# A change to a kernel

A Trainium2 kernel in raw Bass. Each change is traced through the code before it is run; then its result is given, and at the end why.

## The inputs

From the reference program:

~~~python
kernel_name = 'mk_decoder_preln_d1_seqx_r8_6795c0'
~~~

The reference program's inputs, by name, type and shape:

~~~text
x: float32 [128, 64, 128]
ctx_1024: float32 [128, 64, 128]
mask_BxS2_if1: int32 [128, 64]
L0_attn_Wq: float32 [128, 128]
L0_attn_Wk: float32 [128, 128]
L0_attn_Wv: float32 [128, 128]
L0_attn_Wo: float32 [128, 128]
L0_ffn_ln_scale: float32 [128]
L0_ffn_ln_bias: float32 [128]
L0_ffn_gate_w: float32 [8, 128]
L0_ffn_Wg: float32 [8, 128, 256]
L0_ffn_Wu: float32 [8, 128, 256]
L0_ffn_Wd: float32 [8, 256, 128]
L0_ffn_sWg: float32 [128, 256]
L0_ffn_sWu: float32 [128, 256]
L0_ffn_sWd: float32 [256, 128]
~~~

## The kernel

This version passes the check below. Parts that the changes do not touch are left out, as marked.

~~~python
import numpy as np
import concourse.bass as bass
from concourse import mybir
from contextlib import ExitStack
F32 = mybir.dt.float32
BF16 = mybir.dt.bfloat16
F32R = mybir.dt.float32r
I32 = mybir.dt.int32
ALU = mybir.AluOpType
ACT = mybir.ActivationFunctionType
AX = mybir.AxisListType.X
P = 128
SEQS, T, D = 128, 64, 128
# ... lines 14 to 17 left out
GT = 4
GROUPS = TILES // GT
GS = GT * P // T
GN = GT * P
R, C = 8, 2
NP = GS // 2
RH = R // 2
# ... lines 25 to 31 left out
E, INTER, TOP = 8, 256, 2
CH = INTER // P
LN_EPS, DEN_EPS, TOP_EPS = 1e-5, 1e-6, 1e-5
SCALE = DH ** -0.5
MASKED = -1e9 / SCALE
# ... lines 37 to 39 left out
EARLY = 11
PARTS = (EARLY, GROUPS - EARLY)
PART_TILES = [(TOP * GN * n + E * (P - 1)) // P for n in PARTS]
TILE_MAX = sum(PART_TILES)
PART_FIRST = (0, PART_TILES[0])
REGIONS = [GN * n + P for n in PARTS]
PART_SPARE = [m - TOP * GT * n for m, n in zip(PART_TILES, PARTS)]
PART_ROWS = [E * r + m * P for r, m in zip(REGIONS, PART_SPARE)]
PART_AT = (0, PART_ROWS[0])
EARLY_SUM, SUM_EVERY = PART_FIRST[1] + UNROLL - 1, 3
ROWS = sum(PART_ROWS)
ROW = D + 2
NOWHERE = 1 << 20
LAG = 6
E_RING = 6
# ... lines 55 to 66 stand in the diff
    c = np.zeros((P, CONST_N), np.float32)
    def part(name):
        return c[:, CONST_AT[name]:CONST_AT[name] + CONST[name]]
    p = np.arange(P)
    part("ident")[:] = np.eye(P)
    part("late")[:] = np.where((p % T)[:, None] < np.arange(T)[None, :], NEVER, 0.0)
    inv = np.float32(10000.0) ** (-np.arange(HALF, dtype=np.float32) / np.float32(HALF))
    ang = (p % T).astype(np.float32)[:, None] * inv[None, :].astype(np.float32)
    part("cos")[:] = np.cos(ang)
    part("turn")[:] = np.concatenate([-np.sin(ang), np.sin(ang)], axis=1)
    part("row")[:] = (p // DH % RH)[:, None] == np.arange(RH)[None, :]
    part("half")[:] = (p // T)[:, None] == np.arange(C)[None, :]
    part("order")[:] = np.arange(E, 0, -1)[None, :]
    part("before")[:] = p[:, None] < p[None, :]
# ... lines 81 to 86 stand in the diff
    return c
def on(g):
    return not isinstance(g, int) or 0 <= g < GROUPS
def since(g, first):
    return not isinstance(g, int) or g >= first
def decoder_block(nc, x, ctx, mask, wq, wk, wv, wo, ln_scale, ln_bias, gate_w, wg, wu, wd, swg, swu, swd,
                  consts, out):
    routed = nc.dram_tensor("routed", [ROWS, ROW], F32, kind="Internal").ap()
    mixed = nc.dram_tensor("mixed", [TOP * TOKENS, D], F32, kind="Internal").ap()
    with ExitStack() as stack:
        def sb(name, shape, dt=F32):
            room_of[name] = -(-nc.sbuf_base // SB_ALIGN) * SB_ALIGN
            return stack.enter_context(nc.sbuf_tensor(name, shape, dt))
# ... lines 100 to 104 left out
        banks = [pair[:, n * 512:(n + 1) * 512] for pair in (pair_x, pair_y) for n in range(2)]\
            + [stack.enter_context(nc.psum_tensor(f"bank{n}", [P, 512], F32)) for n in range(4, 8)]
        A_O, B_O, FRONT0, FRONT1 = 4, 5, 6, 7
        S_UP, S_O = ((0, 1), (2, 3)), (4, 5)
        F_UP, F_HT, F_X, F_O = (0, 1), (3, 4), (2, 6), (5, 7)
        X = sb("X", [P, TILES, D])
        xfT = sb("xfT", [P, TOKENS])
        con = sb("con", [P, CONST_N])
        wqkvT = sb("wqkvT", [P, 3 * D])
        woT = sb("woT", [P, D])
        gateT = sb("gateT", [P, E])
        gate_sum = sb("gate_sum", [P, E])
        lnp = sb("lnp", [P, 2])
        shared_up_w = sb("shared_up_w", [P, 2, INTER])
        shared_down_w = sb("shared_down_w", [P, CH, D])
        before = sb("before", [P, P], BF16)
# ... lines 121 to 126 stand in the diff
        def const(name):
            return con[:, CONST_AT[name]:CONST_AT[name] + CONST[name]]
        ident, late, cos, turn, row, halves, order = (
            const(n) for n in ("ident", "late", "cos", "turn", "row", "half", "order"))
# ... lines 131 to 134 left out
        a_xn = sb("a_xn", [P, GT, D])
        a_xnT = sb("a_xnT", [P, GN])
        qk = sb("qk", [P, GT * 2 * D])
        rot = sb("rot", [P, GT * 2 * D])
        phi = sb("phi", [P, GT * 2 * D])
# ... lines 140 to 142 left out
        Vblk = sb("Vblk", [P, 2, GS, R, C, E9])
        Qblk = sb("Qblk", [P, RING, 2, RH, T])
        Am = sb("Am", [P, 2, 2, 2, RH, T])
        a_rec = sb("a_rec", [P, 2, R * C])
        a_y = sb("a_y", [P, GT, D])
# ... lines 148 to 151 left out
        b_nm = sb("b_nm", [P, GT])
        b_xn = sb("b_xn", [P, GT, D])
        ctxP = sb("ctxP", [P, GT, D])
        ctxD = sb("ctxD", [P, GS, D])
# ... lines 156 to 162 stand in the diff
        Ex = sb("Ex", [P, 2, 2, 2, RH, T])
        ExT = sb("ExT", [P, 2, 2, R // 2, C, T])
        b_rec = sb("b_rec", [P, 2, R * C])
        c_stat = sb("c_stat", [P, GT, 6])
        c_mv = sb("c_mv", [P, GT, 2])
# ... lines 168 to 174 stand in the diff
        c_pick = sb("c_pick", [P, TOP, GT, E])
        c_sel = sb("c_sel", [P, GT, E], BF16)
        c_m = sb("c_m", [P, GT])
        c_best = sb("c_best", [P, TOP + 1, GT])
        c_pos = sb("c_pos", [P, GT, E])
        c_hit = sb("c_hit", [P, TOP + 1, GT, E])
        c_e = c_hit[:, TOP]
        c_idx = sb("c_idx", [P, 2, GT, TOP], I32)
        c_place = sb("c_place", [P, GT, TOP])
        c_base = sb("c_base", [P, len(PARTS) * E])
        pad = sb("pad", [P, ROW])
        tick = sb("tick", [P, 2])
        t_cnt = sb("t_cnt", [1, len(PARTS) * E])
        t_int = sb("t_int", [1, len(PARTS) * E], I32)
        t_nt = sb("t_nt", [1, len(PARTS) * E])
        t_sq = sb("t_sq", [1, len(PARTS), E, E])
        t_end = sb("t_end", [1, len(PARTS) * E])
        t_ge = Kblk[0:1].rearrange("p m s r n -> p (m s r n)")[:, 0:TILE_MAX * E].rearrange("p (n e) -> p n e", e=E)
        t_e = sb("t_e", [1, TILE_MAX])
        t_st = sb("t_st", [1, TILE_MAX])
        t_pad = sb("t_pad", [1, len(PARTS) * E], I32)
        t_expert = sb("t_expert", [1, TILE_MAX], I32)
        t_row = sb("t_row", [1, TILE_MAX], I32)
# ... lines 198 to 205 left out
        f_x = in_room_of("ExT", "f_x", [P, UNROLL, ROW], F32)
# ... lines 207 to 214 left out
        f_y = in_room_of("Ex", "f_y", [P, UNROLL, D], F32)
        y_in = Cblk[:].rearrange("p m b i c r q e -> p (m b i c r q e)")
        y_in2 = Kblk[:].rearrange("p m s r n -> p (m s r n)")
        names = """w_in x_in0 x_in1 x_in2 con_in s_in m_in ffw_in set_z set_ps set_cp set_ps2 set_d
            a_st a_ag a_pw a_rsd a_xnd a_xnT_ps a_xnTd a_qk_ps a_qkd a_v_ps a_vd a_r2 a_r1 a_mn a_ex a_ph
            a_qT_ps a_kT_ps a_qb a_qb0 a_s a_am a_av a_rc a_yd a_yT_ps a_yTd a_o a_x1
# ... lines 221 to 233 stand in the diff
        block = stack.enter_context(nc.Block())
        tok = x.rearrange("(t s) k d -> (s k) t d", s=2)
        tok_out = out.rearrange("(t s) k d -> (s k) t d", s=2)
        ctx_v = ctx.rearrange("b k d -> k b d")
        ctx_p = ctx.rearrange("(t s) k d -> (s k) t d", s=2)
        mixed_v = mixed.rearrange("(o t p) d -> o p t d", o=TOP, p=P)
        def group(i):
            return bass.ds(i * GT, GT)
# ... lines 242 to 244 left out
        def pair_before(g, j):
            return (g, j - 1) if j else (g - 1, NP - 1)
# ... lines 247 to 250 left out
        def shared_of(s, k):
            return (s - SHARED_FROM) * GS + k - 2 if isinstance(s, int) else -GS
        def routed_slots(slot):
            for n in range(TILE_MAX + LAG):
                slot(*divmod(n, UNROLL))
# ... lines 256 to 261 left out
        def _(sp):
            sp.dma_start(X[:, 0:GT, :], tok[:, 0:GT, :]).then_inc(S["x_in0"], 16)
            sp.dma_start(con[:, :], consts).then_inc(S["con_in"], 16)
# ... lines 265 to 270 left out
            def load_ctx(j):
                sp.dma_start(ctxP[:, :, :], ctx_p[:, group(j), :]).then_inc(S["b_in"], 16)
                for half in range(2):
                    sp.dma_start(ctxD[half * T:(half + 1) * T, :, :],
                                 ctx_v[:, bass.ds(j * GS, GS), :]).then_inc(S["b_in"], 16)
                sp.dma_start(maskB[:, :], mask[bass.ds(j * GS, GS), :].rearrange("b k -> (b k)")
                             .rearrange("(o n) -> o n", o=1).to_broadcast([P, GN])).then_inc(S["b_in"], 16)
# ... lines 278 to 286 left out
            sp.wait_ge(S["set_d"], SET_DVE)
# ... lines 288 to 291 left out
            with sp.Fori(1, GROUPS) as j:
                sp.wait_ge(S["con_in"], 16)
# ... lines 294 to 297 left out
            sp.wait_ge(S["a_s"], NP * GROUPS)
            sp.wait_ge(S["b_s"], NP * GROUPS)
# ... lines 300 to 304 left out
            def pad_lists(part):
                for e in range(E):
                    first = PART_AT[part] + e * REGIONS[part]
                    n = part * E + e
                    at = sp.value_load(t_pad[0:1, n:n + 1], min_val=first, max_val=first + REGIONS[part] - P)
                    sp.dma_start(routed[bass.ds(at, P), :], pad[:, :]).then_inc(S["t_padded"], 16)
            def load_tile(n):
                t, u = divmod(n, UNROLL)
                at = sp.value_load(t_row[0:1, n:n + 1], min_val=0, max_val=ROWS - P)
                if t:
                    sp.wait_ge(f_out[u], 16 * t)
                sp.dma_start(f_x[:, u, :], routed[bass.ds(at, P), :]).then_inc(f_in[u], 16)
# ... lines 317 to 325 left out
                sp.wait_ge(S["y_sum"], i + 1)
                sp.dma_start(tok_out[:, group(i), :], X[:, group(i), :]).then_inc(S["y_st"], 16)
            sp.wait_ge(S["t_ch"], 1)
            pad_lists(0)
# ... lines 330 to 337 stand in the diff
            for n in range(UNROLL, TILE_MAX):
                if n == PART_FIRST[1]:
                    sp.wait_ge(S["t_padded"], 16 * E * len(PARTS))
                load_tile(n)
# ... lines 342 to 344 left out
                i, rest = divmod(n - EARLY_SUM, SUM_EVERY)
# ... lines 346 to 349 left out
            for i in range((TILE_MAX - 1 - EARLY_SUM) // SUM_EVERY - 2, EARLY):
                store(i)
            for u in range(UNROLL):
                sp.wait_ge(f_out[u], 16 * turns_of(u, TILE_MAX))
# ... lines 354 to 357 left out
        def _(pe):
            pe.wait_ge(S["con_in"], 16)
# ... lines 360 to 362 left out
            pe.transpose(banks[1][:, 0:E], b_xn[0:E, 0, :], ident[0:E, 0:E]).then_inc(S["set_ps"], 1)
            pe.wait_ge(S["set_z"], 1)
            pe.wait_ge(S["set_d"], SET_DVE)
# ... lines 366 to 405 left out
            def a_q_T(f, h, c):
# ... lines 407 to 412 left out
                else:
                    pe.wait_ge(S["a_vd"], C * f + C)
                turned_T(FRONT1, 0).then_inc(S["a_qT_ps"], 1)
            def a_k_T(f, h, d):
                pe.wait_ge(S["a_r1"], f + 1)
                pe.wait_ge(S["a_r2"], 2 * f + 2)
                if on(d):
                    pe.wait_ge(S["c_read"], d + 1)
                elif on(h):
                    pe.wait_ge(S["a_yTd"], h + 1)
                turned_T(FRONT0, 1).then_inc(S["a_kT_ps"], 1)
            def a_mask_first(a, j):
                if j == 0:
                    pe.wait_ge(S["a_qb0"], a + 1)
                else:
                    pe.wait_ge(S["a_qb"], (NP - 1) * a + j)
                if j == 0:
                    pe.wait_ge(S["a_ph"], 2 * a + 2)
                if since(a, 2) and not (isinstance(a, int) and NP * (a - 2) + j < 2):
                    pe.wait_ge(S["b_eTd"], NP * (a - 2) + j - 1)
                elif not (isinstance(a, int) and a == 0 and j == 0):
                    pe.wait_ge(S["a_am"], NP * a + j)
                for i in range(2):
                    half = slice(i * T, (i + 1) * T)
                    pe.matmul(banks[i][:, :].rearrange("p (r n) -> p r n", n=T), never[half].rearrange("p c n -> p (c n)"),
                              query[half, :].rearrange("p (o n) -> p o n", o=1).to_broadcast([T, 2 * RH, T]),
                              start=True, stop=False)
            def b_scores_ready(b, j):
                pe.wait_ge(S["b_kb"], NP * b + j + 1)
                if j == 0:
                    pe.wait_ge(S["b_qcd"], b + 1)
# ... lines 444 to 469 stand in the diff
                    for q in range(2 * C):
                        if on(b):
                            ins_b = quarter_scores(2, Qt, Kblk, j, s, q, 1 - q % C, par)
# ... lines 473 to 476 left out
            def a_values(a, j, par):
                pe.wait_ge(S["a_am"], NP * a + j + 1)
                if j == NP // 2:
                    pe.wait_ge(S["a_yd"], 2 * a + 1)
                elif j == 0:
                    if not since(a, 1):
                        pe.wait_ge(S["set_cp"], 3)
                    pe.wait_ge(S["a_vd"], C * a + C)
                    if since(a, 1):
                        pe.wait_ge(S["a_yd"], 2 * a)
                num = banks[A_O][:, j % 2 * H * E9:(j % 2 + 1) * H * E9]\
                    .rearrange("p (i c r e) -> p i c r e", i=2, c=C, e=E9)
# ... lines 489 to 503 left out
            def a_out(h, f):
                if on(f):
                    pe.wait_ge(S["a_vd"], C * f + C)
# ... lines 507 to 529 left out
            def b_probs_T(b, j, a, a_j):
                pe.wait_ge(S["b_e"], NP * b + j + 1)
                if on(a):
                    pe.wait_ge(S["a_am"], NP * a + a_j + 1)
                else:
                    pe.wait_ge(S["b_eTd"], NP * b + j)
                for s in range(2):
                    for rp in range(R // 2):
                        ins = pe.transpose(banks[s][:, rp * P:(rp + 1) * P],
                                           Ex[:, j % 2, rp // 2, s, rp % 2 * 2:rp % 2 * 2 + 2, :]
                                           .rearrange("p r n -> p (r n)"), ident)
                ins.then_inc(S["b_eT_ps"], 1)
            def b_values(b, j, par):
                pe.wait_ge(S["b_eTd"], NP * b + j + 1)
                if j == NP // 2:
                    pe.wait_ge(S["b_yd"], 2 * b + 1)
                elif j == 0:
                    pe.wait_ge(S["b_cb"], 4 * b + 4)
                    if since(b, 1):
                        pe.wait_ge(S["b_yd"], 2 * b)
                for n in range(R):
                    i, c, r = n // RH, n // 2 % C, n % 2
                    at = j % 2 * H * E9 + n * 2 * E9
                    for s, q in QUARTERS:
                        ins = pe.matmul(banks[B_O][s * T + q:s * T + q + TQ, at:at + 2 * E9],
                                        ExT[:, j % 2, s, 2 * i + r, 1 - c, q:q + TQ],
                                        Cblk[:, par, 2 * j + s, i, c, r, :, :].rearrange("p q e -> p (q e)"),
                                        start=True, stop=True)
                ins.then_inc(S["b_av"], 1)
            def c_norm_T(c, h, par):
                pe.wait_ge(S["c_xf"], GT * c + GT)
# ... lines 561 to 567 stand in the diff
                    pe.wait_ge(S["a_ph"], 2 * f + 2)
                elif on(d):
                    pe.wait_ge(S["c_read"], d + 1)
                pe.wait_ge(S["c_xfTd"], c + 1)
# ... lines 572 to 575 left out
            def c_positions(d, h):
# ... lines 577 to 582 left out
                for t in range(GT - 1):
                    later = GT - 1 - t
                    pe.matmul(bank[:, (t + 1) * E:GT * E], ones[:, :],
                              c_sel[:, t:t + 1, :].to_broadcast([P, later, E]), start=False, stop=False,
# ... lines 587 to 590 left out
                ins.then_inc(S["c_ps"], 1)
            def s_up(i):
                if i == 0:
# ... lines 594 to 596 left out
                    pe.wait_ge(S["b_eTd"], NP * GROUPS)
# ... lines 598 to 618 left out
            def step(s, par):
                f, a, h, b, c, d = s + 1, s, s - 1, s - 2, s - 3, s - BEHIND
                odd = 1 - par
# ... lines 622 to 633 left out
                if on(b - 1):
                    b_values(b - 1, 3, odd)
# ... lines 636 to 648 left out
                shared(s, 2)
                scores(a, b, 2, par)
                shared(s, 3)
                if on(a):
# ... lines 653 to 665 stand in the diff
                shared(s, 5)
                shared(s, 6)
                if on(b):
                    b_values(b, 1, par)
# ... lines 670 to 678 left out
                shared(s, 7)
                if on(h):
                    b_norm_T(h, f)
            def shared(s, k):
                i = shared_of(s, k)
                if i in range(GROUPS):
                    s_up(i)
                if i in range(1, GROUPS + 1):
                    s_down(i - 1)
# ... lines 688 to 692 left out
            def tile_T(t, u):
# ... lines 694 to 697 left out
                pe.transpose(banks[F_X[n % 2]][:, 0:P], f_x[:, u, 0:D], ident).then_inc(S["f_xT_ps"], 1)
# ... lines 699 to 729 left out
            def slot(t, u):
# ... lines 731 to 744 left out
        def _(act):
            act.wait_ge(S["set_ps"], 1)
            act.copy(wqkvT[:, :], banks[0][:, 0:3 * D]).then_inc(S["set_cp"], 1)
            act.copy(woT[:, :], banks[0][:, 3 * D:4 * D]).then_inc(S["set_cp"], 1)
            act.wait_ge(S["set_ps2"], 1)
            act.mul(gate_sum[:, :], banks[1][:, E:2 * E], -1.0).then_inc(S["set_cp"], 1)
            def normalise(i, src, rs, nm, dst, s_rs, s_xn):
                act.wait_ge(s_rs, i + 1)
                for t in range(GT):
                    act.activation(dst(t), src(t), ACT.Identity, bias=nm[:, t:t + 1], scale=rs[:, t:t + 1]).then_inc(s_xn, 1)
            def x_tile(i):
                return lambda t: X[:, bass.ds(i * GT + t, 1), :].rearrange("p o d -> p (o d)")
# ... lines 757 to 760 left out
            def a_norm_evac(f):
                act.wait_ge(S["a_xnT_ps"], f + 1)
                act.copy(a_xnT[:, :], banks[FRONT0][:, :]).then_inc(S["a_xnTd"], 1)
            def a_qk_evac(f):
                if since(f, 1):
                    act.wait_ge(S["a_ph"], 2 * f)
                for m, bank in enumerate((FRONT1, FRONT0)):
                    act.wait_ge(S["a_qk_ps"], 2 * f + m + 1)
                    act.copy(qk[:, m * GN:(m + 1) * GN], banks[bank][:, :]).then_inc(S["a_qkd"], 1)
            def a_v_evac(f, par):
                if since(f, 2):
                    act.wait_ge(S["a_av"], NP * (f - 1))
                else:
                    act.wait_ge(S["set_z"], SET_ZERO)
# ... lines 775 to 787 left out
            def a_out_evac(h):
                act.wait_ge(S["a_yT_ps"], h + 1)
                act.copy(a_yT[:, :], banks[FRONT0][:, :]).then_inc(S["a_yTd"], 1)
            def a_mask(a, j):
                act.wait_ge(S["a_s"], NP * a + j + 1)
                if since(a, 1) or j >= 2:
                    act.wait_ge(S["a_av"], NP * a + j - 1)
                act.activation(Am[:, j % 2].rearrange("p i s r n -> p (i s r n)"), pair_x[:, :], ACT.Relu)\
                    .then_inc(S["a_am"], 1)
            def b_context(h, par, i):
                act.wait_ge(S["b_in"], B_LOADS * 16 * (h + 1))
                if since(h, 2):
                    act.wait_ge(S["b_av"], NP * (h - 1))
# ... lines 801 to 805 left out
            def b_norm(h):
                if since(h, 1):
                    act.wait_ge(S["b_qT_ps"], h)
                normalise(h, x_tile(h), b_rs, b_nm, lambda t: b_xn[:, t, :], S["b_rsd"], S["b_xnd"])
            def b_norm_evac(h, par):
                act.wait_ge(S["b_qT_ps"], h + 1)
                if since(h, 2):
                    act.wait_ge(S["b_s"], NP * (h - 1))
                act.copy(Qt[:, par, :], banks[FRONT1][:, :]).then_inc(S["b_qcd"], 1)
            def b_exp(b, j):
                act.wait_ge(S["b_sb"], NP * b + j + 1)
                probs = Ex[:, j % 2].rearrange("p i s r n -> p (i s r n)")
                act.activation(probs, probs, ACT.Exp, scale=SCALE).then_inc(S["b_e"], 1)
            def b_probs_evac(b, j):
                act.wait_ge(S["b_eT_ps"], NP * b + j + 1)
                if since(b, 1) or j >= 2:
# ... lines 822 to 836 stand in the diff
                    act.activation(c_e[:, t, :], c_p[:, t, :], ACT.Exp, scale=-1.0, bias=c_min[:, 0, t:t + 1]).then_inc(S["c_ex"], 1)
            def s_high(i):
                if i >= 2:
                    act.wait_ge(S["s_up"], CH * (i - 1))
# ... lines 841 to 843 left out
                act.copy(s_x_hi[:, i % 2, :], xfT[:, i * GN:(i + 1) * GN]).then_inc(S["s_xh"], 1)
# ... lines 845 to 850 left out
            def step(s, par):
                e, f, a, h, b, c, d = s + 2, s + 1, s, s - 1, s - 2, s - 3, s - BEHIND
                odd = 1 - par
# ... lines 854 to 939 left out
            def tile_T_evac(t, u):
# ... lines 941 to 944 left out
                act.copy(f_xT_hi[:, u % 3, :], banks[F_X[n % 2]][:, 0:P]).then_inc(S["f_xTd"], 1)
# ... lines 946 to 948 left out
            def tile_end(t, u):
                act.wait_ge(S["f_dn"], t * UNROLL + u + 1)
                act.activation(f_y[:, u, :], banks[F_O[(t * UNROLL + u) % 2]][:, 0:D], ACT.Copy, scale=f_x[:, u, D:D + 1]).then_inc(S["f_yd"], 1)
            def slot(t, u):
# ... lines 953 to 961 left out
        def _(pool):
# ... lines 963 to 973 left out
            def rsqrt(i, mv, rs, nm, s_ag, s_pw, s_rs, s_xn):
# ... lines 975 to 977 left out
                pool.tensor_tensor(rs[:, :], mv[:, :, 1], epsilon[:, :], ALU.add).then_inc(s_pw, 1)
                pool.tensor_tensor(nm[:, :], mv[:, :, 0], minus_one[:, :], ALU.mult).then_inc(s_pw, 1)
# ... lines 980 to 982 left out
                pool.tensor_tensor(nm[:, :], nm[:, :], rs[:, :], ALU.mult).then_inc(s_rs, 1)
            def c_variance(c):
                pool.wait_ge(S["c_rsd"], c + 1)
                pool.tensor_tensor(c_rs2[:, :], c_mv[:, :, 1], c_rs[:, :], ALU.mult).then_inc(S["c_v1"], 1)
                pool.wait_ge(S["c_v1"], c + 1)
                pool.tensor_tensor(c_rs2[:, :], c_rs2[:, :], c_rs[:, :], ALU.mult).then_inc(S["c_v2"], 1)
                pool.wait_ge(S["c_v2"], c + 1)
                pool.tensor_tensor(c_rs2[:, :], c_rs2[:, :], epsilon[:, :], ALU.add).then_inc(S["c_ve2"], 1)
# ... lines 991 to 995 left out
            def a_block(g, j, par):
                if j == 1:
                    pool.wait_ge(S["a_ph"], 2 * g + 1)
                if since(g, 1):
                    pool.wait_ge(S["a_s"], NP * (g - 1) + j + 1)
                build(Qblk, qT[:, par, :], j).then_inc(S["a_qb"], 1)
            def b_block(g, j, par):
                if j == 0:
                    pool.wait_ge(S["b_cTd"], g + 1)
                if since(g, 1):
                    pool.wait_ge(S["b_s"], NP * (g - 1) + j + 1)
                build(Kblk, ctxT[:, par, :], j).then_inc(S["b_kb"], 1)
            def a_rope(f):
                pool.wait_ge(S["a_qkd"], 2 * f + 2)
                if since(f, 1):
                    pool.wait_ge(S["a_kT_ps"], f)
                src = qk[:, :].rearrange("p (n s f) -> p n s f", s=2, f=HALF)
                dst = phi[:, :].rearrange("p (n s f) -> p n s f", s=2, f=HALF)
                for half in range(2):
                    pool.tensor_tensor(dst[:, :, half, :], src[:, :, 1 - half, :],
                                       turn[:, half * HALF:(half + 1) * HALF].rearrange("p (o f) -> p o f", o=1)
                                       .to_broadcast([P, GT * 2 * H, HALF]),
                                       ALU.mult).then_inc(S["a_r2"], 1)
            def c_destination(d, par):
                pool.wait_ge(S["c_cp"], d + 1)
                if since(d, 1):
# ... lines 1022 to 1028 stand in the diff
            def c_scatter(d, par, k):
                if k == 0:
                    pool.wait_ge(S["c_idxd"], d + 1)
                    pool.wait_ge(S["c_put"], d + 1)
                    pool.wait_ge(S["c_ch"], C_STEPS * d + C_STEPS)
                    if since(d, 1):
                        pool.wait_ge(S["c_tick"], d)
# ... lines 1036 to 1043 stand in the diff
                pool.wait_ge(S["a_vd"], C * GROUPS)
                pool.tensor_copy(shared_up_hi[:, :, :], shared_up_w[:, :, :]).then_inc(S["w_hi"], 1)
                pool.wait_ge(S["w_hi"], 1)
                pool.tensor_tensor(shared_up_lo[:, :, :], shared_up_w[:, :, :], shared_up_hi[:, :, :], ALU.subtract)\
# ... lines 1048 to 1054 left out
            def values_of_a(a, j):
                if a in range(GROUPS):
                    pool.wait_ge(S["a_av"], NP * a + j + 1)
            def values_of_b(b, j):
                if b in range(GROUPS):
                    pool.wait_ge(S["b_av"], NP * b + j + 1)
            def step(s, par):
                e, f, a, h, b, c, d = s + 2, s + 1, s, s - 1, s - 2, s - 3, s - BEHIND
# ... lines 1063 to 1069 stand in the diff
                    a_block(a, 2, par)
                if sent:
                    values_of_b(b - 1, 2)
                    c_scatter(d - 1, odd, 4)
                if on(e) and (not s_before(s, -1)):
                    rsqrt(e, a_mv, a_rs, a_nm, S['a_ag'], S['a_pw'], S['a_rsd'], S['a_xnd'])
# ... lines 1076 to 1089 stand in the diff
                    c_destination(d, par)
                    for k in range(GT * TOP):
                        c_scatter(d, par, k)
                if on(a):
                    a_block(a, 3, par)
                if on(h):
                    b_block(h, 0, odd)
                    b_block(h, 1, odd)
                    b_block(h, 2, odd)
# ... lines 1099 to 1109 left out
                if not s_is_last(s) and on(d):
                    values_of_a(a, 2)
                    c_scatter(d, par, 0)
                if on(f):
                    a_block(f, 1, odd)
                if s_is_last(s):
# ... lines 1116 to 1122 stand in the diff
            for m in range(2):
                for c in range(C):
                    mark = halves[:, c:c + 1].rearrange("p (a o) -> p a o", o=1)
                    pool.tensor_copy(Vblk[:, m, :, :, c, DH], mark.to_broadcast([P, GS, R]))
                    for q in range(2):
                        mark = halves[:, q:q + 1].rearrange("p (a o) -> p a o", o=1)
                        ins = pool.tensor_copy(Cblk[:, m, :, :, c, :, q, DH],
                                               mark.rearrange("p (b i) r -> p b i r", i=1).to_broadcast([P, GS, 2, RH // 2]))
            ins.then_inc(S["set_z"], 1)
            steps(step)
            def tile_scatter(t, u):
                pool.wait_ge(S["f_yd"], t * UNROLL + u + 1)
                pool.indirect_dma_start(mixed[:, :],
                                        bass.IndirectOffsetOnAxis(ap=f_x[:, u, D + 1:D + 2].bitcast(I32), axis=0),
                                        f_y[:, u, :], None, bounds_check=TOP * TOKENS - 1, oob_is_err=False)\
                    .then_inc(f_out[u], 16)
            def slot(t, u):
# ... lines 1140 to 1142 left out
            routed_slots(slot)
        @block.vector
        def _(dve):
# ... lines 1146 to 1153 left out
            def x_tile(i):
                return lambda t: X[:, bass.ds(i * GT + t, 1), :].rearrange("p o d -> p (o d)")
            def a_statistics(f):
                dve.wait_ge(S["x_in2" if since(f, X_FIRST // GT) else "x_in1" if f else "x_in0"], 16)
# ... lines 1158 to 1165 left out
            def a_feature(f, par):
                dve.wait_ge(S["a_ex"], f + 1)
                if since(f, 2):
                    dve.wait_ge(S["a_qb"], (NP - 1) * (f - 1))
                    dve.wait_ge(S["a_s"], NP * (f - 1))
# ... lines 1171 to 1173 left out
            def a_first_block(f, par):
                dve.wait_ge(S["a_ph"], 2 * f + 1)
                if since(f, 1):
                    dve.wait_ge(S["a_s"], NP * (f - 1) + 1)
# ... lines 1178 to 1181 left out
            def a_divide(g, m):
                dve.wait_ge(S["a_av"], NP * g + (m + 1) * (NP // 2))
# ... lines 1184 to 1188 left out
                dve.scalar_tensor_tensor(a_y[:, 2 * m:2 * m + 2, :].rearrange("p t (n e) -> p t n e", e=DH),
                                         a_rec[:, :, :].rearrange("p t (n o) -> p t n o", o=1).to_broadcast([P, 2, H, DH]),
                                         1.0 / DEN_EPS, num[:, :, :, 0:DH], ALU.min, ALU.mult).then_inc(S["a_yd"], 1)
# ... lines 1192 to 1199 left out
            def b_context(h, par):
                dve.wait_ge(S["b_cT_ps"], h + 1)
                dve.wait_ge(S["b_in"], B_LOADS * 16 * (h + 1))
                if since(h, 2):
                    dve.wait_ge(S["b_s"], NP * (h - 1))
                dve.scalar_tensor_tensor(ctxT[:, par, :], maskB[:, :], 0.0, banks[FRONT1][:, :], ALU.not_equal, ALU.mult)\
                    .then_inc(S["b_cTd"], 1)
            def b_shift(b, j):
                dve.wait_ge(S["b_s"], NP * b + j + 1)
                scores = pair_y[:, :].rearrange("p (r n) -> p r n", n=T)
                dve.tensor_reduce(mx[:, j % 2, :], scores, AX, ALU.max).then_inc(S["b_mx"], 1)
                dve.wait_ge(S["b_mx"], NP * b + j + 1)
                if since(b, 1) or j >= 2:
                    dve.wait_ge(S["b_eT_ps"], NP * b + j - 1)
# ... lines 1214 to 1216 left out
            def b_divide(g, m):
                dve.wait_ge(S["b_av"], NP * g + (m + 1) * (NP // 2))
# ... lines 1219 to 1222 left out
                dve.tensor_tensor(quotient, quotient,
                                  b_rec[:, :, :].rearrange("p t (n o) -> p t n o", o=1).to_broadcast([P, 2, H, DH]),
                                  ALU.mult).then_inc(S["b_qt"], 1)
                dve.wait_ge(S["b_qt"], 2 * g + m + 1)
                xs = X[:, bass.ds(g * GT + 2 * m, 2), :].rearrange("p t (n e) -> p t n e", e=DH)
                dve.tensor_tensor(xs, xs, quotient, ALU.add).then_inc(S["b_yd"], 1)
# ... lines 1229 to 1236 left out
            def c_chain(c):
                def chain(ins, n):
                    ins.then_inc(S["c_ch"], 1)
                    dve.wait_ge(S["c_ch"], C_STEPS * c + n)
                return chain
            hit = c_hit[:, 0, :, :]
            def c_softmax(c):
                chain = c_chain(c)
# ... lines 1245 to 1250 left out
            def c_pick_of(src, n, chain, at):
                chain(dve.tensor_tensor(hit, src, per_token(c_min[:, n, :]), ALU.is_equal), at)
                chain(dve.tensor_tensor(hit, hit, per_expert(order), ALU.mult), at + 1)
                chain(dve.tensor_reduce(c_m[:, :], hit, AX, ALU.max), at + 2)
                chain(dve.tensor_tensor(c_pick[:, n, :, :], per_expert(order), per_token(c_m[:, :]), ALU.is_equal), at + 3)
            def c_first(d):
                chain = c_chain(d)
                c_pick_of(c_p[:, :, :], 0, chain, 4)
                chain(dve.scalar_tensor_tensor(c_t[:, :, :], c_pick[:, 0, :, :], TAKEN, c_p[:, :, :], ALU.mult, ALU.add), 8)
            def c_second(d):
                chain = c_chain(d)
                chain(dve.tensor_reduce(c_min[:, 1, :], c_t[:, :, :], AX, ALU.min), 9)
                c_pick_of(c_t[:, :, :], 1, chain, 10)
                dve.tensor_tensor(c_sel[:, :, :], c_pick[:, 0, :, :], c_pick[:, 1, :, :], ALU.add).then_inc(S["c_seld"], 1)
            def c_weights(d, par):
                chain = c_chain(d)
                dve.wait_ge(S["c_ex"], GT * d + GT)
                dve.wait_ge(S["c_idxd"], min(d + 1, GROUPS - 1))
                chain(dve.tensor_tensor(c_hit[:, 0:TOP, :, :], c_pick[:, :, :, :],
                                        c_e[:, :, :].rearrange("p (o t) e -> p o t e", o=1).to_broadcast([P, TOP, GT, E]),
                                        ALU.mult), 14)
                chain(dve.tensor_reduce(c_best[:, :, :], c_hit[:, :, :, :], AX, ALU.add), 15)
# ... lines 1273 to 1279 stand in the diff
                dve.wait_ge(S["c_ps"], d + 1)
                bank = banks[FRONT0]
                lists = int(d >= EARLY) * E
                base = c_base[:, lists:lists + E]
                dve.tensor_tensor(c_pos[:, :, :], bank[:, 0:GT * E].rearrange("p (t e) -> p t e", e=E),
                                  per_expert(base), ALU.add).then_inc(S["c_posd"], 1)
                dve.wait_ge(S["c_posd"], d + 1)
                dve.tensor_tensor(base, base, bank[:, GT * E:(GT + 1) * E], ALU.add).then_inc(S["c_read"], 1)
                dve.tensor_tensor(c_hit[:, 0:TOP, :, :], c_pick[:, :, :, :],
                                  c_pos[:, :, :].rearrange("p (o t) e -> p o t e", o=1).to_broadcast([P, TOP, GT, E]),
                                  ALU.mult).then_inc(S["c_hitd"], 1)
                dve.wait_ge(S["c_hitd"], d + 1)
                dve.tensor_reduce(c_idx[:, par, :, :].rearrange("p t n -> p n t"), c_hit[:, 0:TOP, :, :], AX, ALU.max)\
                    .then_inc(S["c_idxd"], 1)
            links = [0]
            def link(ins):
                links[0] += 1
                ins.then_inc(S["t_ch"], 1)
                dve.wait_ge(S["t_ch"], links[0])
            by_list = [1, len(PARTS), E, E]
            def tiles_per_expert():
                dve.wait_ge(S["c_read"], GROUPS)
                link(dve.tensor_copy(t_pad[:, :], c_base[0:1, :]))
                link(dve.tensor_tensor(t_cnt[:, :], c_base[0:1, :], const("region")[0:1, :], ALU.subtract))
                link(dve.tensor_scalar(t_int[:, :], t_cnt[:, :], float(P - 1), None, ALU.add))
                link(dve.tensor_scalar(t_int[:, :], t_int[:, :], TILE_BITS, None, ALU.arith_shift_right))
                link(dve.tensor_copy(t_nt[:, :], t_int[:, :]))
                upto = const("upto")[0:1, :].rearrange("p (o a b) -> p o a b", o=1, b=E)
                link(dve.tensor_tensor(t_sq[:, :, :, :], upto.to_broadcast(by_list),
                                       t_nt[:, :].rearrange("p (n o e) -> p n o e", n=len(PARTS), o=1).to_broadcast(by_list),
                                       ALU.mult))
                link(dve.tensor_reduce(t_end[:, :].rearrange("p (n a) -> p n a", n=len(PARTS)), t_sq[:, :, :, :], AX, ALU.add))
            def tiles(stage):
                for part, (first, count) in enumerate(zip(PART_FIRST, PART_TILES)):
# ... lines 1314 to 1326 left out
                        link(dve.tensor_tensor(t_st[:, here], const("tile_row")[0:1, here], t_st[:, here], ALU.subtract))
# ... lines 1328 to 1348 left out
            def step(s, par):
                e, f, a, h, b, c, d = s + 2, s + 1, s, s - 1, s - 2, s - 3, s - BEHIND
                odd = 1 - par
# ... lines 1352 to 1455 left out
            dve.wait_ge(S["set_z"], 2)
            dve.memset(pad[:, D + 1:D + 2].bitcast(I32), NOWHERE).then_inc(S["set_d"], 1)
            dve.wait_ge(S["con_in"], 16)
            dve.tensor_copy(before[:, :], const("before")).then_inc(S["set_d"], 1)
# ... lines 1460 to 1465 stand in the diff
            dve.wait_ge(S["set_ps"], 1)
            dve.tensor_scalar(gateT[:, :], banks[1][:, 0:E], lnp[:, 0:1], None, ALU.mult).then_inc(S["set_d"], 1)
            dve.tensor_scalar(rot[:, P:P + E], banks[1][:, 0:E], lnp[:, 1:2], None, ALU.mult).then_inc(S["set_d"], 1)
            dve.wait_ge(S["set_cp"], 3)
            steps(step)
            def tile_low(t, u):
                n = t * UNROLL + u
                dve.wait_ge(S["f_xTd"], n + 1)
                if since(t, 1) or u >= 3:
# ... lines 1475 to 1477 left out
            def hidden(t, u):
                dve.wait_ge(S["f_si"], t * UNROLL + u + 1)
                dve.tensor_tensor(f_h[:, u % 3, :], f_sg[:, u % 3, :], banks[F_UP[(t * UNROLL + u) % 2]][:, INTER:2 * INTER],
                                  ALU.mult).then_inc(S["f_hd"], 1)
# ... lines 1482 to 1484 left out
            def mixed_sum(i, o):
                u = i % Y_RING
                xs = X[:, group(i), :].rearrange("p t d -> p (t d)")
                if o == 0:
                    dve.wait_ge(y_ld[u], 32 * (i // Y_RING + 1))
                    dve.tensor_tensor(xs, xs, y_in[:, u * GN:(u + 1) * GN], ALU.add).then_inc(S["y_ad"], 1)
                else:
                    dve.wait_ge(S["y_ad"], i + 1)
                    dve.tensor_tensor(xs, xs, y_in2[:, u * GN:(u + 1) * GN], ALU.add).then_inc(S["y_sum"], 1)
            def slot(t, u):
# ... lines 1495 to 1526 left out
~~~

## The check

Each version is built for the chip and then run in the instruction-level simulator with its race detector on. The run must end, and the outputs must be finite and agree with the reference within bounds. A version can fail by a data race, a semaphore race, a deadlock, NaN or inf, wrong values, a read of memory that it has not written, or a refusal by the build. The simulator fills memory that was never written with NaN and refuses most reads of bytes that still belong to an earlier tile.

## Change 1, to the kernel above

~~~diff
--- before.py
+++ after.py
@@ -55,12 +55,13 @@
 TILE_BITS = 7
 C_STEPS = 19
 X_FIRST = 4 * GT
+ROW_SLOTS = 3
 B_LOADS = 4
-SET_ZERO, SET_DVE = 9, 8
+SET_ZERO, SET_DVE = 9, 9
 Y_RING = 4
 SB_ALIGN = 32
 CONST = {"ident": P, "late": T, "cos": HALF, "turn": C * HALF, "row": RH, "half": C, "order": E, "before": P,
-         "region": len(PARTS) * E, "place": GT * TOP, "upto": E * E, "tile": TILE_MAX, "tile_row": TILE_MAX}
+         "region": len(PARTS) * E, "place": GT * TOP, "upto": E * E, "share": C, "tile": TILE_MAX, "tile_row": TILE_MAX}
 CONST_AT = dict(zip(CONST, np.cumsum([0, *CONST.values()])[:-1].tolist()))
 CONST_N = sum(CONST.values())
 def shape_constants():
@@ -81,6 +82,7 @@
     part("region")[:] = np.concatenate([at + np.arange(E) * r for at, r in zip(PART_AT, REGIONS)])[None, :]
     n = np.arange(GT * TOP)
     part("place")[:] = p[:, None] + (n // TOP * P + n % TOP * TOKENS)[None, :]
+    part("share")[:] = np.where((p % C)[:, None] == np.arange(C)[None, :], MASKED, 0.0)
     part("upto")[:] = np.tril(np.ones((E, E))).reshape(1, -1)
     part("tile")[:] = np.concatenate([np.arange(m) for m in PART_TILES])[None, :]
     part("tile_row")[:] = np.concatenate([at // P + np.arange(m) for at, m in zip(PART_AT, PART_TILES)])[None, :]
@@ -121,6 +123,7 @@
         ones = sb("ones", [P, P], BF16)
         never = sb("never", [P, C, T], BF16)
         query = sb("query", [P, T], BF16)
+        couple = sb("couple", [P, T // 2], BF16)
         minus_half = sb("minus_half", [P, GT])
         epsilon = sb("epsilon", [P, GT])
         minus_one = sb("minus_one", [P, GT])
@@ -156,7 +159,7 @@
         maskB = sb("maskB", [P, GN], I32)
         ctxT = sb("ctxT", [P, 2, GN])
         mask_rows = sb("mask_rows", [P, SEQS // T, T], I32)
-        bias = sb("bias", [P, SEQS // T, T], BF16)
+        bias = sb("bias", [P, SEQS // T, C, T], BF16)
         Kblk = sb("Kblk", [P, RING, 2, RH, T])
         Cblk = sb("Cblk", [P, 2, GS, 2, C, RH // 2, 2, E9])
         mx = sb("mx", [P, 2, 2 * R])
@@ -168,7 +171,7 @@
         c_rs = sb("c_rs", [P, GT])
         c_nm = sb("c_nm", [P, GT])
         c_rs2 = sb("c_rs2", [P, GT])
-        c_row = sb("c_row", [P, 2, GT, TOP, ROW])
+        c_row = sb("c_row", [P, ROW_SLOTS, GT, TOP, ROW])
         c_p = sb("c_p", [P, GT, E])
         c_t = sb("c_t", [P, GT, E])
         c_min = sb("c_min", [P, TOP, GT])
@@ -221,13 +224,13 @@
             b_st b_ag b_pw b_rsd b_xnd b_qT_ps b_qcd b_in b_cT_ps b_cTd b_bi b_kb b_cb b_s b_mx b_sb
             b_e b_eT_ps b_eTd b_av b_rc b_qt b_yd
             c_st c_ag c_pw c_rsd c_xf c_cp c_v1 c_v2 c_ve2 c_rsd2 c_xfT_ps c_xfTd c_lg_ps c_ch c_ex c_seld
-            c_ps c_posd c_hitd c_read c_idxd c_put c_next c_tick c_sc0 c_sc1
+            c_ps c_posd c_hitd c_read c_idxd c_put c_next c_tick c_sc0 c_sc1 c_sc2
             t_ch t_done t_spare t_padded
             s_xh s_xl s_up s_si s_hd s_dn s_ac
             f_xT_ps f_xTd f_xTl w_hi w_lo f_up f_si f_hd f_hT_ps f_hTd f_dn f_yd
             y_ad y_sum y_st""".split()
         S = {n: stack.enter_context(nc.semaphore(n)) for n in names}
-        c_sc = [S["c_sc0"], S["c_sc1"]]
+        c_sc = [S["c_sc0"], S["c_sc1"], S["c_sc2"]]
         f_in = [stack.enter_context(nc.semaphore(f"f_in{u}")) for u in range(UNROLL)]
         f_out = [stack.enter_context(nc.semaphore(f"f_out{u}")) for u in range(UNROLL)]
         y_ld = [stack.enter_context(nc.semaphore(f"y_ld{u}")) for u in range(Y_RING)]
@@ -330,8 +333,8 @@
             sp.wait_ge(S["t_done"], 1)
             sp.wait_ge(S["t_padded"], 16 * E)
             sp.wait_ge(S["t_spare"], 16 * len(PARTS))
-            for m in range(2):
-                sp.wait_ge(c_sc[m], 16 * GT * TOP * (GROUPS // 2))
+            for m in range(ROW_SLOTS):
+                sp.wait_ge(c_sc[m], 16 * GT * TOP * len(range(m, GROUPS, ROW_SLOTS)))
             for n in range(UNROLL):
                 load_tile(n)
             pad_lists(1)
@@ -444,26 +447,26 @@
                     pe.wait_ge(S["b_bi"], 1)
                 if not (isinstance(b, int) and b == 0 and j == 0):
                     pe.wait_ge(S["b_sb"], NP * b + j)
-            def b_mask_of(b, j, s):
-                n, row = divmod(GS * b + 2 * j + s, T)
+            def b_mask_of(b, j):
+                n, row = divmod(GS * b + 2 * j, T)
                 for i in range(2):
                     half = slice(i * T, (i + 1) * T)
-                    pe.matmul(banks[2 + i][:, s * RH * T:(s + 1) * RH * T].rearrange("p (r n) -> p r n", r=RH),
-                              query[half, row:row + 1].to_broadcast([T, P]),
-                              bias[half, n:n + 1, :].to_broadcast([T, RH, T]), start=True, stop=False)
+                    pe.matmul(banks[2 + i][:, :].rearrange("p (s r n) -> p s r n", s=2, r=RH),
+                              couple[half, row // 2:row // 2 + 1].to_broadcast([T, P]),
+                              bias[half, n, :, :].rearrange("p s (r n) -> p s r n", r=1).to_broadcast([T, 2, RH, T]),
+                              start=True, stop=False)
             def quarter_scores(first_bank, stationary, moving, j, s, q, half, par):
                 rows = slice(q * DH * RH, (q + 1) * DH * RH)
                 return pe.matmul(banks[first_bank + q // C][half * T:(half + 1) * T, s * RH * T:(s + 1) * RH * T],
                                  stationary[rows, par, (2 * j + s) * T:(2 * j + s + 1) * T], moving[rows, j, s, :, :],
-                                 start=False, stop=(s == 1 or first_bank == 2))
+                                 start=False, stop=(s == 1))
             def scores(a, b, j, par):
                 if on(a):
                     a_mask_first(a, j)
                 if on(b):
                     b_scores_ready(b, j)
+                    b_mask_of(b, j)
                 for s in range(2):
-                    if on(b):
-                        b_mask_of(b, j, s)
                     for q in range(2 * C):
                         if on(a):
                             ins_a = quarter_scores(0, Kt, Qblk, j, s, q, q % C, par)
@@ -561,7 +564,7 @@
                 if on(h):
                     pe.wait_ge(S["a_x1"], h + 1)
                 for t in range(GT):
-                    ins = pe.transpose(banks[FRONT1][:, t * P:(t + 1) * P], c_row[:, par, t, 0, 0:D], ident)
+                    ins = pe.transpose(banks[FRONT1][:, t * P:(t + 1) * P], c_row[:, c % ROW_SLOTS, t, 0, 0:D], ident)
                 ins.then_inc(S["c_xfT_ps"], 1)
             def c_logits(c, f, d):
                 if on(f):
@@ -653,13 +656,14 @@
                     a_values(a, 1, par)
                 if not s_is_last(s) and on(d):
                     c_positions(d, h)
+                if on(b):
+                    b_values(b, 0, par)
+                if on(f):
+                    a_k_T(f, h, d)
+                shared(s, 4)
                 if on(c):
                     c_norm_T(c, h, odd)
-                if on(f):
-                    a_k_T(f, h, d)
-                shared(s, 4)
-                if on(b):
-                    b_values(b, 0, par)
+                if on(b):
                     b_probs_T(b, 1, a, 2)
                 if on(f):
                     a_q_T(f, h, c)
@@ -822,15 +826,16 @@
                     act.wait_ge(S["b_av"], NP * b + j - 1)
                 act.copy(ExT[:, j % 2].rearrange("p s r c q -> p (s r c q)"), pair_x[:, :]).then_inc(S["b_eTd"], 1)
             def c_norm(c, par):
-                if since(c, 2):
-                    act.wait_ge(c_sc[par], 16 * TOP * GT // 2 * (c - par))
-                normalise(c, x_tile(c), c_rs, c_nm, lambda t: c_row[:, par, t, 0, 0:D], S["c_rsd"], S["c_xf"])
+                slot = c % ROW_SLOTS
+                if since(c, ROW_SLOTS):
+                    act.wait_ge(c_sc[slot], 16 * TOP * GT * (c // ROW_SLOTS))
+                normalise(c, x_tile(c), c_rs, c_nm, lambda t: c_row[:, slot, t, 0, 0:D], S["c_rsd"], S["c_xf"])
             def c_norm_evac(c, par):
                 act.wait_ge(S["c_xfT_ps"], c + 1)
                 act.copy(xfT[:, c * GN:(c + 1) * GN], banks[FRONT1][:, :]).then_inc(S["c_xfTd"], 1)
             def c_second_row(c, par):
                 act.wait_ge(S["c_xf"], GT * c + GT)
-                act.copy(c_row[:, par, :, 1, 0:D], c_row[:, par, :, 0, 0:D]).then_inc(S["c_cp"], 1)
+                act.copy(c_row[:, c % ROW_SLOTS, :, 1, 0:D], c_row[:, c % ROW_SLOTS, :, 0, 0:D]).then_inc(S["c_cp"], 1)
             def c_exp(c):
                 act.wait_ge(S["c_ch"], C_STEPS * c + 3)
                 for t in range(GT):
@@ -1022,7 +1027,7 @@
                     pool.wait_ge(S["c_next"], d)
                 else:
                     pool.wait_ge(S["set_d"], SET_DVE)
-                pool.tensor_copy(c_row[:, par, :, :, D + 1:ROW].bitcast(I32).rearrange("p t n o -> p t (n o)"),
+                pool.tensor_copy(c_row[:, d % ROW_SLOTS, :, :, D + 1:ROW].bitcast(I32).rearrange("p t n o -> p t (n o)"),
                                  c_place[:, :, :]).then_inc(S["c_put"], 1)
                 pool.wait_ge(S["c_put"], d + 1)
                 pool.tensor_scalar(c_place[:, :, :], c_place[:, :, :], float(GN), None, ALU.add).then_inc(S["c_next"], 1)
@@ -1036,8 +1041,8 @@
                     carry_wait(1).then_inc(S["c_tick"], 1)
                 t, n = divmod(k, TOP)
                 pool.indirect_dma_start(routed[:, :], bass.IndirectOffsetOnAxis(ap=c_idx[:, par, t, n:n + 1], axis=0),
-                                        c_row[:, par, t, n, :], None, bounds_check=ROWS - 1, oob_is_err=False)\
-                    .then_inc(c_sc[par], 16)
+                                        c_row[:, d % ROW_SLOTS, t, n, :], None, bounds_check=ROWS - 1, oob_is_err=False)\
+                    .then_inc(c_sc[d % ROW_SLOTS], 16)
             def split_shared_weights():
                 pool.wait_ge(S["s_in"], 3 * 16)
                 pool.wait_ge(S["a_xnT_ps"], GROUPS)
@@ -1063,7 +1068,7 @@
                 odd = 1 - par
                 sent = on(d - 1) and not s_is_last(s - 1)
                 if sent:
-                    values_of_a(a - 1, NP - 1)
+                    values_of_a(a - 1, 3)
                     for k in range(1, 4):
                         c_scatter(d - 1, odd, k)
                 if on(a):
@@ -1076,14 +1081,17 @@
                 if s_is_last(s):
                     for n in range(0, 3):
                         split_weights(n)
+                if on(f):
+                    a_rope(f)
                 if sent:
                     values_of_b(b - 1, 3)
-                    for k in range(5, GT * TOP):
-                        c_scatter(d - 1, odd, k)
-                if on(f):
-                    a_rope(f)
+                    c_scatter(d - 1, odd, 5)
                 if on(c):
                     rsqrt(c, c_mv, c_rs, c_nm, S['c_ag'], S['c_pw'], S['c_rsd'], S['c_xf'])
+                if sent:
+                    values_of_a(a, 0)
+                    for k in range(6, GT * TOP):
+                        c_scatter(d - 1, odd, k)
                 if on(b):
                     b_block(b, 3, par)
                 if s_is_last(s):
@@ -1116,7 +1124,11 @@
                     for n in range(6, 8):
                         split_weights(n)
             pool.wait_ge(S["m_in"], 2 * 16)
-            pool.tensor_scalar(bias[:, :, :], mask_rows[:, :, :], 0.0, MASKED, ALU.is_equal, ALU.mult).then_inc(S["b_bi"], 1)
+            pool.wait_ge(S["con_in"], 16)
+            share = const("share")
+            for n in range(C):
+                ins = pool.tensor_scalar(bias[:, :, n, :], mask_rows[:, :, :], 0.0, share[:, n:n + 1], ALU.is_equal, ALU.mult)
+            ins.then_inc(S["b_bi"], 1)
             pool.wait_ge(S["set_z"], SET_ZERO - 1)
             rsqrt(0, a_mv, a_rs, a_nm, S["a_ag"], S["a_pw"], S["a_rsd"], S["a_xnd"])
             pool.wait_ge(S["con_in"], 16)
@@ -1273,7 +1285,7 @@
                 chain(dve.scalar_tensor_tensor(c_m[:, :], c_best[:, TOP, :], TOP_EPS, c_best[:, 0, :], ALU.mult, ALU.add), 16)
                 chain(dve.tensor_tensor(c_m[:, :], c_m[:, :], c_best[:, 1, :], ALU.add), 17)
                 chain(dve.reciprocal(c_m[:, :], c_m[:, :]), 18)
-                chain(dve.tensor_tensor(c_row[:, par, :, :, D].rearrange("p t n -> p n t"), c_best[:, 0:TOP, :],
+                chain(dve.tensor_tensor(c_row[:, d % ROW_SLOTS, :, :, D].rearrange("p t n -> p n t"), c_best[:, 0:TOP, :],
                                         c_m[:, :].rearrange("p (o t) -> p o t", o=1).to_broadcast([P, TOP, GT]), ALU.mult),
                       C_STEPS)
             def c_index(d, par):
@@ -1460,6 +1472,9 @@
             dve.tensor_copy(never[:, :, :], late.rearrange("p (o n) -> p o n", o=1).to_broadcast([P, C, T]))\
                 .then_inc(S["set_d"], 1)
             dve.tensor_tensor(query[:, :], ident[:, 0:T], ident[:, T:2 * T], ALU.add).then_inc(S["set_d"], 1)
+            dve.wait_ge(S["set_d"], 4)
+            one_of_two = query[:, :].rearrange("p (m c) -> p c m", c=C)
+            dve.tensor_tensor(couple[:, :], one_of_two[:, 0], one_of_two[:, 1], ALU.add).then_inc(S["set_d"], 1)
             dve.tensor_copy(c_base[:, :], const("region")).then_inc(S["set_d"], 1)
             dve.tensor_copy(c_place[:, :, :].rearrange("p t n -> p (t n)"), const("place")).then_inc(S["set_d"], 1)
             dve.wait_ge(S["w_in"], 7 * 16)
~~~

### Trace

1. Hunks in order.
- `ROW_SLOTS = 3`; `SET_DVE` 8 to 9; constant `share` of width C.
- `share[p, n]` is MASKED where `p % 2 == n`, else 0.
- New bf16 tile `couple` [P, 32].
- `bias` becomes [P, 2, C, T].
- `c_row` gets 3 slots.
- New semaphore `c_sc2`.
- SP final waits on `c_sc[m]` recounted.
- `b_mask_of` writes all of banks 2 and 3 once per pair; `stop=(s == 1)`.
- PE `c_norm_T` reads slot `c % 3`.
- PE step order becomes `b_values(b,0)`, `a_k_T`, `shared(s,4)`, `c_norm_T`, `b_probs_T(b,1,a,2)`, `a_q_T`.
- ACT `c_norm` and `c_second_row` use slot `c % 3`, with a new wait.
- Pool `c_destination` and `c_scatter` use slot `d % 3`.
- Pool step: `a_rope` moves earlier; scatters 6 and 7 move after `rsqrt(c)`, behind `values_of_a(a, 0)`.
- Pool set-up writes `bias` in two instructions.
- DVE `c_weights` uses slot `d % 3`; DVE set-up builds `couple`.

2. Sizes. 128·64/128 = 64 tiles, GROUPS = 16, GS = 8, NP = 4, RH = 4, GN = 512. `NP - 1` equals 3, so `values_of_a(a - 1, 3)` is the same wait. SBUF grows by 4·2·130·4 = 4160 bytes for `c_row`, 256 for `bias`, 64 for `couple` and 8 for `con`, 4488 bytes in all. The total cannot be formed from the printed lines.

3. Mask values. `query[p, k]` is 1 where `p % 64 == k`. `one_of_two[:, c, m]` is `query[p, 2m + c]`, so `couple[p, m]` is 1 where `(p % 64) // 2 == m`. For b=0, j=0: n=0, row=0, and column 0 selects rows 0 and 1 of each half. Output (s, r, k) is `bias[0, n, s, k] + bias[1, n, s, k]`. `share` zeroes the row whose parity differs from s, leaving the mask of sequence `row + s`, as in the old code. For b=8, j=1: 66 gives n=1, row=2, column 1, rows 2 and 3. For b=15, j=3: 126 gives n=1, row=62, column 31, the last column of `couple`. `row` is always even. Adding an exact 0 leaves the values equal.

4. Operands. The output is 2·4·64 = 512 fp32 columns, exactly one bank. The moving operand `p s (r n) -> p s r n` with r=1 is [64, 2, 1, 64], broadcast to [64, 2, 4, 64], three free dims. Both operands are bf16 and start at partition `i*T`. The Pool `tensor_scalar` has an fp32 immediate and an fp32 [P, 1] scalar from SBUF, with no PSUM operand. Its two writes cover `bias[:, :, 0, :]` and `bias[:, :, 1, :]`, disjoint bytes.

5. Does `b_bi` on the second instruction cover the first? The Trainium skill, "TensorE: Matmul & The Clock Gate", gives GpSimd as strict FIFO per Q7 core, and each core writes the same 16 partitions in both instructions. PE waits `b_bi >= 1` in `b_scores_ready`, which now directly precedes `b_mask_of`. `share` is read after the added `con_in >= 16`.

6. PSUM written bits. One `start=True` per bank clears the bits and sets all 512 columns on 128 partitions. Each `quarter_scores` then adds once to its (bank `2 + q // 2`, half, s) region. No second `start` falls in between, so s=0 and s=1 both add onto the mask. `stop` arrives on s=1, the form the a side uses on banks 0 and 1. The overwrite of `pair_y` follows `b_sb >= NP*b + j`, the last DVE read of the previous pair.

7. `set_d` count. In DVE order: pad memset 1, `before` 2, `never` 3, `query` 4, `couple` 5, `c_base` 6, `c_place` 7, `gateT` 8, `rot` 9. The old list has 8, agreeing with the old `SET_DVE`, so no hidden increment exists. `wait_ge(set_d, 4)` therefore means `query` is complete before `couple` reads it. PE waits `set_d >= 9` before its steps, which covers `couple`.

8. `c_row` ring. Group d adds 8·16 = 128 to `c_sc[d % 3]`. `c_norm(3)` waits `c_sc0 >= 128` (group 0), `c_norm(7)` waits `c_sc1 >= 256` (groups 1, 4), and `c_norm(15)` waits `c_sc0 >= 640` (groups 0, 3, 6, 9, 12). Can group c's own scatters fill the count? They follow `c_cp >= d+1` through `c_destination` and `c_put`, and `c_cp` follows `c_norm(d)`, so they cannot. SP waits 6·128, 5·128 and 5·128, all 16 groups. The weight column is written at chain step 19, downstream of `c_norm(d)`; the place column follows `c_cp`.

9. `c_idx` still has two slots. Is `c_idx[:, par]` of group d rewritten while scatters of d−2 still read it? `c_index(d)` waits `c_ps`, which descends from `c_norm(d)`. Before, that waited for group d−2 to complete; now it waits only for d−3. For d=2, `since(2, 3)` is false and no `c_sc` wait precedes it.

10. Other edges to d−2. BEHIND is left out. It can be bounded: the old `c_norm(s-3)` needed group s−5, and the old step placed scatters 5 to 7 of `d-1` just before `rsqrt(c)`, which fits d = s−4. Then scatters 6 and 7 of group g are issued in Pool step g+5, now after `rsqrt(g+2)`. `c_index(g+2)` falls in step g+6. Its chain passes `c_variance(g+2)` on Pool, whose place is left out, and PE waits on later Pool work (`a_qb` from `a_block(a, 3)`, which comes after the scatters). These order the issue of the scatters, not their completion. The first completion wait for group g is `c_norm(g+3)`, on ACT in step g+6. PE reaches `c_positions(g+2)` after `a_values(a, 1)`, which waits `a_am` from ACT `a_mask(a, 1)`. If ACT runs `c_norm(c)` before that `a_mask`, the edge is closed. The diff moves `c_norm_T` later on PE, to just after `c_positions`, and `rsqrt(c)` sits after `a_rope(f)` on Pool. The ACT step order is left out, so this edge is neither closed nor shown open. The body of `carry_wait` is also unprinted.

11. PE reorder. `c_norm_T` writes FRONT1 and keeps `a_x1 >= h+1`; it still precedes `a_q_T`, whose first waits are left out. It now follows `a_k_T`, which uses FRONT0 and `c_read >= d+1`. `b_values(b,0)` keeps its `b_eTd`, `b_cb` and `b_yd` waits and still follows `c_positions`. Is there a cycle? The wait of `b_values(b,0)` for `b_eTd >= NP*b+1` previously stood after `c_norm_T` and `a_k_T`. If ACT placed `c_norm_evac(c)` before `b_probs_evac(b,0)`, PE and ACT would block each other; the ACT order is unprinted.

12. Pool reorder. `a_rope(f)` waits `a_qkd >= 2f+2` before `values_of_b(b-1, 3)`; neither producer needs scatter 5. `values_of_a(a,0)` waits `a_av >= 4a+1` before `b_block(b,3)` and `a_block(a,3)`. PE runs `a_values(a,0)` before pair 2, and pair 0 needs only blocks from the previous step or DVE, so the wait is met. `rsqrt(c)` before the scatters is likely safe from deadlock: `c_norm(c)` waits for `rsqrt(c)`, not the reverse.

13. Weighing. Values, counts and PSUM bits check out, and the printed lines show no certain fault. The possible faults, in order met: a space refusal for 4488 more bytes, a PE/ACT cycle (step 11), and a race on `c_idx`. The riskiest access is the `c_idx[:, par]` write in `c_index(d)`; the closing line would be `act.wait_ge(c_sc[slot], 16 * TOP * GT * (c // ROW_SLOTS))` for c = d+1, provided it precedes `c_ps`. A pass is forecast narrowly, with a data race as the likeliest failure.

Verdict before the run: it passes the check (chance of passing: 55 in 100).

### Result

The version failed with a data race.

~~~text
RaceCondition: Single-core race (core 0)
WRITE(c_idx) without proper synchronization with prior op READ(c_idx) that updates c_sc0 to 16, but this WRITE only waited on c_sc0 >= 0.
Prior Instruction I-19543 :  PL DMACopy out=[dt.float32@routed_set:[[130, 69376], [1, 130]]] in=[dt.float32@c_row_set:[[3120, 128], [1, 130]], dt.int32@c_idx_set:[[16, 128], [1, 1]], R[Pool_val_69375_19541]] queue=qPoolDynamic mode=Copy oob_is_err=False cce_op=AluOpType.bypass single_packet=False ant_dge_precooked=False  update:S[c_sc0]+=16
Current Instruction I-22018 : DVE TensorReduce wait:S[c_hitd]>=3 out=[dt.int32@c_idx_set:[[16, 128], [1, 2], [2, 4]]] in=[dt.float32@c_hit_set:[[96, 128], [8, 8], [1, 8]]] op=AluOpType.max axis=AxisListType.X  update:S[c_idxd]++1
~~~

## Trying a fix

Step 9 found this. The writer waits `c_hitd` >= 3, so it is `c_index(2)`; the reader takes `c_sc0` to 16, so it is a scatter of group 0. `c_idx` needs `ROW_SLOTS` slots, so that `c_norm`'s `c_sc` wait guards its reuse too.

~~~diff
--- before.py
+++ after.py
@@ -183,5 +183,5 @@
         c_hit = sb("c_hit", [P, TOP + 1, GT, E])
         c_e = c_hit[:, TOP]
-        c_idx = sb("c_idx", [P, 2, GT, TOP], I32)
+        c_idx = sb("c_idx", [P, ROW_SLOTS, GT, TOP], I32)
         c_place = sb("c_place", [P, GT, TOP])
         c_base = sb("c_base", [P, len(PARTS) * E])
@@ -1041,5 +1041,5 @@
                     carry_wait(1).then_inc(S["c_tick"], 1)
                 t, n = divmod(k, TOP)
-                pool.indirect_dma_start(routed[:, :], bass.IndirectOffsetOnAxis(ap=c_idx[:, par, t, n:n + 1], axis=0),
+                pool.indirect_dma_start(routed[:, :], bass.IndirectOffsetOnAxis(ap=c_idx[:, d % ROW_SLOTS, t, n:n + 1], axis=0),
                                         c_row[:, d % ROW_SLOTS, t, n, :], None, bounds_check=ROWS - 1, oob_is_err=False)\
                     .then_inc(c_sc[d % ROW_SLOTS], 16)
@@ -1302,5 +1302,5 @@
                                   ALU.mult).then_inc(S["c_hitd"], 1)
                 dve.wait_ge(S["c_hitd"], d + 1)
-                dve.tensor_reduce(c_idx[:, par, :, :].rearrange("p t n -> p n t"), c_hit[:, 0:TOP, :, :], AX, ALU.max)\
+                dve.tensor_reduce(c_idx[:, d % ROW_SLOTS, :, :].rearrange("p t n -> p n t"), c_hit[:, 0:TOP, :, :], AX, ALU.max)\
                     .then_inc(S["c_idxd"], 1)
             links = [0]
~~~

`c_index(2)` now writes slot 2, which no earlier group used. `c_index(3)` reuses slot 0 and descends from `c_norm(3)`, which waits `c_sc0` >= 128, all eight scatters of group 0. No wait is added, so no new cycle arises. The tile grows by 32 bytes per partition, and the build had accepted the larger 4488. The remaining risk is a later fault that the stop at group 2 hid, such as a wrong order in the last groups. Chance of passing: 87 in 100.

The patched version passed the check.

The run confirms that three `c_idx` slots remove the race and that the third slot fits; no fault hidden behind the first showed, though the patched version was not run on a chip. The patch cures the fault, adds no wait and gives up no part of the change. That `c_index(3)` descends from `c_norm(3)` rests partly on left-out lines; the pass supports it. The three edits were tested only together.

## Why change 1 failed

An engine may rewrite a slot whose bytes an unfinished DMA still reads only once it is ordered after that DMA's completion; the Trainium skill, "DMA: Bandwidth & Descriptors", gives the completion semaphore as the available ordering. In the kernel above, `c_norm(c)` waited for the scatters of group c−2, which protected the two-slot `c_idx`. Overwritten offsets would send rows to wrong places in `routed`; whether a chip would show it is unsettled (not run).

The trace in hindsight. Step 9 found the fault: "For d=2, `since(2, 3)` is false and no `c_sc` wait precedes it." Step 10 then offered a rescue, "If ACT runs `c_norm(c)` before that `a_mask`, the edge is closed", and called the edge "neither closed nor shown open". Step 13 weighed that unverified ordering towards a pass with "the printed lines show no certain fault".

The change removed the visible completion wait for group d−2, kept `c_idx` at two slots and added no replacement. That evidence favoured a data race. For d = 2 the rescue's `c_norm(c)` is `c_norm(3)`, which does wait for group 0; the message gives the write only `c_sc0 >= 0`, so neither that wait nor another on `c_sc0` was ordered before the write.

Step 10 also misstates the reorder as "later on PE, to just after `c_positions`". That was the old place of `c_norm_T`; it now follows `b_values(b, 0, par)`, `a_k_T` and `shared(s, 4)`. Step 10 also puts the old scatters 5 to 7 "just before `rsqrt(c)`", though `a_rope(f)` stood between them; the order it relies on is unaffected. The counts in steps 2, 7 and 8 hold. The cycle and the space refusal that steps 11 and 13 feared did not occur: the patched version keeps the reorder, adds a little more SBUF and passed.

To carry over. When a ring is deepened and its DMA-completion wait relaxed, list every buffer those DMAs read or write, the offset tile of an indirect DMA included, and check that each has the new depth or a completion wait of its own. If one keeps the old depth and no printed completion wait covers its rewrite, forecast a race.
